# A change to a kernel

A Trainium2 kernel in raw Bass. Each change is traced through the code before it is run; then its result is given, and at the end why.

## The inputs

From the reference program:

~~~python
kernel_name = 'mk_audio_tower_d1_tok_audfeat256_r4_e2b839'
~~~

The reference program's inputs, by name, type and shape:

~~~text
x: float32 [64, 1, 10240]
L0_tok_conv0_w: float32 [128, 1, 10]
L0_tok_conv0_b: float32 [128]
L0_tok_conv1_w: float32 [128, 128, 8]
L0_tok_conv1_b: float32 [128]
L0_tok_conv2_w: float32 [128, 128, 4]
L0_tok_conv2_b: float32 [128]
L0_tok_conv3_w: float32 [128, 128, 4]
L0_tok_conv3_b: float32 [128]
L0_tok_n0_w: float32 [128]
L0_tok_n0_b: float32 [128]
L0_tok_n1_w: float32 [128]
L0_tok_n1_b: float32 [128]
L0_tok_n2_w: float32 [128]
L0_tok_n2_b: float32 [128]
L0_tok_n3_w: float32 [128]
L0_tok_n3_b: float32 [128]
L0_tok_n4_w: float32 [128]
L0_tok_n4_b: float32 [128]
L0_tok_mlp_w1: float32 [128, 512]
L0_tok_mlp_b1: float32 [512]
L0_tok_mlp_w2: float32 [512, 512]
L0_tok_mlp_b2: float32 [512]
L0_tok_mlp_w3: float32 [512, 1]
L0_tok_mlp_b3: float32 [1]
L0_attn_Wq: float32 [64, 64]
L0_attn_bq: float32 [64]
L0_attn_Wk: float32 [64, 64]
L0_attn_bk: float32 [64]
L0_attn_Wv: float32 [64, 64]
L0_attn_bv: float32 [64]
L0_ffn_route_id: int32 [64]
L0_ffn_Wi: float32 [128, 64]
L0_ffn_bi: float32 [128]
L0_ffn_Wr: float32 [2, 16, 128, 128]
L0_ffn_br: float32 [2, 16, 128]
L0_ffn_Ws: float32 [2, 1, 128, 128]
L0_ffn_bs: float32 [2, 1, 128]
L0_ffn_Wo: float32 [64, 128]
L0_ffn_bo: float32 [64]
~~~

## The kernel

This version passes the check below. Parts that the changes do not touch are left out, as marked.

~~~python
from contextlib import ExitStack
import concourse.bass as bass
from concourse import mybir
F32 = mybir.dt.float32
F32R = mybir.dt.float32r
BF16 = mybir.dt.bfloat16
I32 = mybir.dt.int32
ALU = mybir.AluOpType
ACT = mybir.ActivationFunctionType
AX = mybir.AxisListType
P = 128
B = 64
L = 10240
EPS = 1e-5
TEMP = 1e-5
T0, T1, T2, T3 = 2048, 512, 256, 128
K0, STR0 = 10, 5
LPAD = L + 6
GS = 4
NG = B // GS
HALF = T0 // 2
XW = STR0 * (HALF - 1) + K0 + 0
NTAP = K0 + 1
# ... lines 24 to 34 left out
EW = P + 1
D = 64
CB, CG, CN = 0, 3, 6
CG4, CN4, CM1, CM2, CW3, CBQ, CBK, CBI = 9, 10, 11, 15, 19, 23, 24, 25
NCOLS = 26
FAR = 1e30
W = 4
# ... lines 42 to 53 left out
FULL = conv_tiles(LOOP_FROM)
FULLN = norm_tiles(LOOP_FROM)
def before(g, tiles, full_from):
# ... lines 57 to 67 left out
def waits_behind(eng, sem, count, *others):
    others = [(s, c if isinstance(c, int) else eng.compute_val(c)) for s, c in others]
    eng.wait_ge(sem, count)
    for s, c in others:
        until(eng, s, c)
def each_iteration(eng, step, before_last=None):
# ... lines 74 to 82 left out
CHUNKS = 4
CH = HALF // CHUNKS
# ... lines 85 to 103 left out
def has(g, what):
    if not isinstance(g, int):
        return True
    return {"conv1": g < NG, "conv2": 0 <= g - 1 < NG, "conv3": 0 <= g - 2 < NG, "next": g + 1 < NG,
            "batch": 0 <= g - 1 and g <= LAST}[what]
def tiles_of(g, tiles, full):
    return tiles(g) if isinstance(g, int) else full
def audio_kernel(nc, a, out):
    with ExitStack() as ctx:
        F = ctx.enter_context(nc.sbuf_tensor("F", [P, B * T3], F32))
# ... lines 114 to 126 stand in the diff
    with ExitStack() as ctx:
        def sb(name, shape, dt=F32, at=None):
            return (at or ctx).enter_context(nc.sbuf_tensor(name, shape, dt))
        def sem(name):
            return outer.enter_context(nc.semaphore(name))
        convs = ctx.enter_context(ExitStack())
# ... lines 133 to 168 left out
        with ExitStack() as cv:
# ... lines 170 to 176 left out
            N = sb("N", [P, NRING, T1], F32, cv)
            AF = sb("AF", [P, NRING, T1], F32, cv)
        scratch = nc.dram_tensor("scratch", (ROWS, B * T0), BF16, kind="Internal").ap()
# ... lines 180 to 190 left out
        turned = sem("turned")
# ... lines 192 to 233 left out
        block = ctx.enter_context(nc.Block())
        @block.sync
        def _(sp):
            sp.dma_start(wraw[:, :, :], a["wconv"]).then_inc(w_in, 16)
            x = a["xpad"]
            halves = bass.AP(x.tensor, x.offset, [(LPAD, B), (STR0 * HALF, 2), (1, XW)])
            sp.dma_start(xs[:, :], halves).then_inc(x_in, 16)
            sp.wait_ge(tg_clear, 1)
            sp.wait_ge(gram_act, 1)
            for t in range(0, BLK, 2):
                sp.dma_start(TG[STR0 * t:STR0 * t + K0, t, :], Gs[0:K0, :]).then_inc(tg_in, 16)
            bias_row = Gs[K0:K0 + 1, :].unsqueeze(1).broadcast_to([1, BLK, NTAP])
            sp.dma_start(TG[BW:BW + 1, :, :], bias_row).then_inc(tg_in, 16)
            sp.wait_ge(ones_set, 2)
            for i in range(3 * NTAP, ROWS):
                sp.dma_start(scratch[i, :].rearrange("(p t) -> p t", p=P), ones_bf[:, :]).then_inc(ones_out, 16)
            for m in range(CHUNKS * NTAP):
                c, k = divmod(m, NTAP)
                sp.wait_ge(low_ready, m + 1)
                dst = scratch[k:3 * NTAP:NTAP, :].rearrange("i (p c t) -> c p i t", p=P, c=CHUNKS)[c]
                sp.dma_start(dst, S[:, m % SR, :, :]).then_inc(rows_out[m % SR], 16)
            sp.wait_ge(ones_out, 16 * (ROWS - 3 * NTAP))
            for i in range(SR):
                sp.wait_ge(rows_out[i], 16 * len(range(i, CHUNKS * NTAP, SR)))
            def load(clip, slot):
                for q in range(3):
                    src = scratch[:, bass.ds(clip * T0, T0)]
                    sp.dma_start(R[ROWS * q:ROWS * (q + 1), slot, :], src).then_inc(r_in[slot], 16)
            for s in range(4):
                load(s, s)
            with sp.Fori(0, NG - 1) as i:
                for s in range(4):
                    sp.wait_ge(conv0_done, i * 16 + (4 * s + 4))
                    load(i * 4 + (4 + s), s)
            sp.wait_ge(conv0_done, B * 4)
            for dst, name in ((raw1, "mlp1"), (raw2, "mlp2")):
                sp.dma_start(dst, a[name]).then_inc(mlp_in, 16)
        @block.gpsimd
        def _(pool):
            pool.wait_ge(x_in, 16)
            W = STEP_T * STR0
            def stage(i):
                for d in range(2):
                    waits_behind(pool, x_in, 16, (turned, i * 2 + (d - 1)))
                    nc.gpsimd.tensor_copy(xst[:, d, 0:W + 5], xs[:, bass.ds(i * (2 * W) + d * W, W + 5)]).then_inc(staged, 1)
# ... lines 279 to 284 left out
            def borders0(clip, slot):
                waits_behind(pool, x_in, 16, (h0_low, clip * 4 + 4), (conv1_done, clip - 1))
# ... lines 287 to 290 left out
            def square(g, par, n, tile):
# ... lines 292 to 296 left out
                nc.gpsimd.tensor_tensor(sqf[:, :], y, y, ALU.mult).then_inc(sq_done, 1)
# ... lines 298 to 311 left out
            def step(g, par):
                tiles = tiles_of(g, conv_tiles, FULL)
                norms = tiles_of(g, norm_tiles, FULLN)
                if has(g, "conv1"):
                    for s in range(3):
                        borders0(g * 4 + (s + 1), (s + 1) % 2)
                        square(g, par, s, tiles[s])
                first = 3 if has(g, "conv1") else 0
                squares = [lambda n=n: square(g, par, n, tiles[n]) for n in range(first, len(tiles))]
                edges = [lambda n=n: borders(g, n, norms[n]) for n in range(len(norms))]
                for f in edges[:2]:
                    f()
                if has(g, "conv1"):
                    order = edges[2:4] + squares[:1] + edges[4:]
                    if has(g, "next"):
                        order += [lambda: borders0(g * 4 + 4, 0)]
                    order += squares[1:]
                else:
                    order = edges[2:] + squares
                for work in order:
                    work()
            each_iteration(pool, step)
        @block.scalar
        def _(act):
# ... lines 336 to 355 left out
            def roots(c):
                act.wait_ge(inv_ready, c + 1)
                part = slice(c * CH, (c + 1) * CH)
# ... lines 359 to 371 left out
            def centre(g, par, n, tile):
# ... lines 373 to 375 left out
                src = CONV[bank_of(tile)]
# ... lines 377 to 380 left out
                bias = bc[:, level - 1:level]
# ... lines 382 to 384 left out
            def relu(g, par, n, tile):
# ... lines 386 to 389 left out
                src = N[:, slot, :]
                if level == 3:
                    dst = F[:, bass.ds((g - 3) * (GS * T3), GS * T3)]
                elif level == 1:
                    src = src.rearrange("p (q r) -> p r q", r=2)
                    dst = AF[:, slot, :].rearrange("p (r q) -> p r q", r=2)
                else:
                    src = src.rearrange("p (s q r) -> p r s q", r=2, s=2)
                    dst = AF[:, slot, :].rearrange("p (r s q) -> p r s q", r=2, s=2)
                if level != 3:
                    until(act, al_done, splits_before(g) + max(n - NRING + 1, 0))
                nc.scalar.activation(dst, src, ACT.Relu, scale=cols[:, CG + level - 1:CG + level],
                                     bias=cols[:, CN + level - 1:CN + level]).then_inc(relu_done, 1)
# ... lines 403 to 405 left out
            def step(g, par):
                tiles = tiles_of(g, conv_tiles, FULL)
                norms = tiles_of(g, norm_tiles, FULLN)
                conv1 = has(g, "conv1")
                if conv1:
                    for s in range(2):
                        for r in range(4):
                            relu0(g * 4 + (s + 1), (s + 1) % 2, r)
                        centre(g, par, s, tiles[s])
                if has(g, "batch"):
                    act.wait_ge(iv_done, g * 4)
                    until(act, parts_done, g * 5 - 8)
                    nc.scalar.activation(rs[:, :], iv[:, :], ACT.Sqrt).then_inc(rs_done, 1)
                if conv1:
                    for r in range(4):
                        relu0(g * 4 + 3, 1, r)
                    centre(g, par, 2, tiles[2])
                relus = [lambda n=n: relu(g, par, n, norms[n]) for n in range(len(norms))]
                centres = [lambda n=n: centre(g, par, n, tiles[n]) for n in range(3 if conv1 else 0, len(tiles))]
                ahead = [lambda r=r: relu0(g * 4 + 4, 0, r) for r in range(4)] if conv1 and has(g, "next") else []
                if conv1:
                    order = relus[:4] + centres[:1] + ahead[:1] + relus[4:5] + ahead[1:2] + relus[5:6] + centres[1:2] \
                        + relus[6:] + ahead[2:] + centres[2:]
                else:
                    order = relus + centres
                for work in order:
                    work()
            each_iteration(act, step)
        @block.vector
        def _(dve):
# ... lines 436 to 495 left out
            def inverse(c):
                part = slice(c * CH, (c + 1) * CH)
# ... lines 498 to 524 left out
            def split(g, par, n, tile):
# ... lines 526 to 531 left out
                if level == 1:
                    src = AF[:, slot, :].rearrange("p (r q) -> p r q", r=2)
                    hi, lo = (A1[:, part, :, s, 1:T2 + 1] for part in range(2))
                    until(dve, conv2_done, (g - 1) * 2)
                else:
                    src = AF[:, slot, :].rearrange("p (r s q) -> p r s q", r=2, s=2)
# ... lines 538 to 544 left out
            def step(g, par):
# ... lines 546 to 590 left out
            def split_weights():
# ... lines 592 to 597 left out
                nc.vector.tensor_tensor(W3[:, :, 1], w3, W3[:, :, 0].bitcast(F32), ALU.subtract).then_inc(wsetup, 1)
# ... lines 599 to 601 left out
        def _(pe):
            pe.wait_ge(c0_in, 16)
            pe.wait_ge(ones_set, 1)
            nc.tensor.matmul(bank[4][:, 0:NTAP], onesC[:, :], c0[:, :], start=True, stop=True).then_inc(gram_steps, 1)
            pe.wait_ge(gram_steps, 2)
            nc.tensor.matmul(bank[5][0:NTAP, 0:NTAP], c0c[:, :], c0c[:, :], start=True, stop=True).then_inc(gram_steps, 1)
# ... lines 608 to 611 left out
            def turn(i, d):
                waits_behind(pe, const_in, 80, (staged, i * 2 + (d + 1)), (xt0_ready, i * 2 + (d - 1)))
# ... lines 614 to 616 left out
                mm.then_inc(turned, 1)
# ... lines 618 to 660 left out
            def conv_small(g, level, s, fill):
# ... lines 662 to 664 left out
                first, buf, w = (8, A1, T2) if level == 2 else (12, A2, T3)
                dst = CONV[bank_of(tile)]
# ... lines 667 to 705 left out
            def step(g, par):
# ... lines 707 to 756 left out
            each_iteration(pe, step)
MLP_ORDER = ((2, 0), (1, 0), (1, 1), (2, 1), (1, 2), (1, 3), (2, 2), (2, 3))
PASSES = ((0, 0), (0, 1), (1, 0))
def mlp_order(i):
    return [t for t in MLP_ORDER if t[0] == 2 or not isinstance(i, int) or i + 1 < NG]
def mlp_before(i):
    return i * 8 + KC
def mlp_steps(eng, step):
    step(0, 0)
    step(1, 1)
    with eng.Fori(1, NG // 2 - 1) as i:
        for d in range(2):
# ... lines 769 to 775 stand in the diff
        def sb(name, shape, dt=F32):
            return ctx.enter_context(nc.sbuf_tensor(name, shape, dt))
        def sem(name):
            return outer.enter_context(nc.semaphore(name))
# ... lines 780 to 784 left out
        Lrow = sb("Lrow", [2, B * T3])
        mlp_setup = sem("mlp_setup")
        f_high = sem("f_high")
        f_low = sem("f_low")
        z_sums = sem("z_sums")
        z_gelu = sem("z_gelu")
        z_high = sem("z_high")
# ... lines 792 to 805 stand in the diff
                act.wait_ge(z_sums, n + 1)
                until(act, z_low, n - 3)
                b = CM1 + m if layer == 1 else CM2 + m
                nc.scalar.activation(Z[:, at, :], bank[at][:, :], ACT.Gelu, bias=cols[:, b:b + 1]).then_inc(z_gelu, 1)
            def logits(i, par):
                act.wait_ge(logit_sums, i * KC + KC)
                nc.scalar.activation(Lrow[:, bass.ds(i * DM, DM)], bank[4 + par][0:2, :], ACT.Copy).then_inc(logit_rows, 1)
            for m in range(KC):
                gelu(m, m, 1, m)
# ... lines 815 to 820 stand in the diff
            logits(NG - 1, (NG - 1) % 2)
        @block.vector
        def _(dve):
            def split_f(i, par):
                nc.vector.tensor_copy(Fp[:, par, 0, :], F[:, bass.ds(i * DM, DM)]).then_inc(f_high, 1)
                dve.wait_ge(f_high, i + 1)
                nc.vector.tensor_tensor(Fp[:, par, 1, :], F[:, bass.ds(i * DM, DM)], Fp[:, par, 0, :].bitcast(F32),
                                        ALU.subtract).then_inc(f_low, 1)
            def split_z(n, at, hi, lo):
# ... lines 830 to 832 left out
                nc.vector.tensor_tensor(lo, Z[:, at, :], hi.bitcast(F32), ALU.subtract).then_inc(z_low, 1)
# ... lines 834 to 836 left out
            nc.vector.tensor_tensor(W2[:, 1], raw2, W2[:, 0].bitcast(F32), ALU.subtract).then_inc(mlp_setup, 1)
# ... lines 838 to 840 left out
            def step(i, par):
                for j, (layer, m) in enumerate(mlp_order(i)):
                    n = mlp_before(i) + j
                    if layer == 1:
                        split_z(n, j % KC, Z1[:, 1 - par, 0, m, :], Z1[:, 1 - par, 1, m, :])
# ... lines 846 to 851 stand in the diff
        @block.tensor
        def _(pe):
            def chunk(n, at, layer, m, par):
                until(pe, z_gelu, n - 3)
                k = 0
                depth = 1 if layer == 1 else KC
                for kc in range(depth):
                    for w, x in PASSES:
# ... lines 860 to 863 left out
                        mm = nc.tensor.matmul(bank[at][:, :], lhs, rhs, start=(k == 0), stop=(k == 3 * depth - 1))
# ... lines 865 to 878 left out
            def step(i, par):
                order = mlp_order(i)
                for j, (layer, m) in enumerate(order):
                    n = mlp_before(i) + j
                    if j == 0:
                        pe.wait_ge(z_low, KC if isinstance(i, int) and i == 0 else i * 8 + 2)
                    if (layer, m) == (1, 0):
                        pe.wait_ge(f_low, i + 2)
                    chunk(n, j % KC, layer, m, par if layer == 2 else 1 - par)
                    if j == 0 and not (isinstance(i, int) and i == 0):
# ... lines 889 to 906 stand in the diff
        wi = sb("wi", [P, P])
# ... lines 908 to 925 stand in the diff
        sd = sb("sd", [P, W, 3, 3, GS])
        Xn = sb("Xn", [P, W, 2, P])
        H0 = sb("H0", [P, W, GS, D])
        Xc = sb("Xc", [P, W, 2, GS, D])
        Xa = sb("Xa", [P, W, 2, GS, D])
# ... lines 931 to 935 left out
        psum_ = sb("prob_sums", [P, W, 2, GS])
        PT = sb("PT", [P, W, GS, P])
        H1 = sb("H1", [P, W, GS, D])
        H1b = sb("H1b", [P, W, GS, D])
# ... lines 940 to 954 stand in the diff
        stats = [sem(f"stats{i}") for i in range(3)]
        moments = [sem(f"moments{i}") for i in range(3)]
        var_eps = [sem(f"var_eps{i}") for i in range(3)]
        root = [sem(f"root{i}") for i in range(3)]
# ... lines 959 to 978 left out
        h1_ready = sem("h1_ready")
# ... lines 980 to 982 left out
        experts_in = [sem(f"experts_in{h}") for h in range(W)]
        out_done = sem("out_done")
        o_ready = sem("o_ready")
        stored = [sem(f"stored{h}") for h in range(W)]
# ... lines 987 to 993 stand in the diff
        def each_round(eng, steps, behind_first=None):
            one = rounds(steps)
            one(0, ("attention",))
            if behind_first:
                behind_first()
            with eng.Fori(1, ROUNDS) as k:
                one(k, ("attention", "experts"))
            one(ROUNDS, ("experts",))
        def att(h):
            return bank[h]
        def exp(h):
            return bank[W + h]
# ... lines 1006 to 1013 stand in the diff
                sp.dma_start(dst, a[name]).then_inc(tail_in, 16)
            sp.wait_ge(experts_sum, 3)
            def fetch(k, h):
                sp.wait_ge(hidden_ready[2], k * W + (h + 1))
                for c in range(GS):
                    e = sp.value_load(route[0:1, bass.ds(k * (W * GS) + (h * GS + c), 1)], min_val=0, max_val=NE - 1)
                    for l in range(2):
                        sp.dma_start(GW[:, h, c, l, :], wx[:, l, bass.ds(e, 1), :].rearrange("p o w -> p (o w)"))\
                            .then_inc(experts_in[h], 16)
            with sp.Fori(0, NG // W) as k:
                for h in range(W):
                    fetch(k, h)
                for h in range(W):
                    sp.wait_ge(o_ready, k * W + (h + 1))
                    dst = out[bass.ds(k * (W * GS) + h * GS, GS)].rearrange("b c d -> c b d")
                    sp.dma_start(dst, O[:, h]).then_inc(stored[h], 16)
            for h in range(W):
# ... lines 1031 to 1078 stand in the diff
                    .then_inc(ft_ready, 1)
            def root_of(norm, n):
                def f(q, h):
                    act.wait_ge(var_eps[norm], q + 1)
                    nc.scalar.activation(sd[:, h, norm, 1, 0:n], sd[:, h, norm, 0, 0:n], ACT.Sqrt).then_inc(root[norm], 1)
                return f
            def first(q, h):
                act.wait_ge(norm_turned[0], q + 1)
                nc.scalar.activation(H0[:, h].rearrange("p b n -> p (b n)"), att(h)[:, 0:GS * D], ACT.Relu,
                                     scale=cols[:, CG4:CG4 + 1], bias=cols[:, CN4:CN4 + 1]).then_inc(h0_ready, 1)
            def turned(i):
                def f(q, h):
                    act.wait_ge(norm_turned[1 + i], q + 1)
                    nc.scalar.activation(XT[:, h, i].rearrange("p a c -> p (a c)"), (att, exp)[i](h)[:, 0:2 * P], ACT.Copy)\
                        .then_inc(xt_ready[i], 1)
                return f
            def queries_keys(q, h):
                act.wait_ge(qk_done, q + 1)
                for i, b in ((0, CBQ), (1, CBK)):
                    nc.scalar.activation(QK[:, h, i].rearrange("p a c -> p (a c)"), att(h)[:, i * 2 * P:(i + 1) * 2 * P],
                                         ACT.Identity, bias=cols[:, b:b + 1]).then_inc(qk_ready, 1)
            def probs(q, h):
                act.wait_ge(shift_ready, q + 1)
                for c in range(GS):
                    nc.scalar.activation(PR[:, h, c, :], att(h)[:, c * P:(c + 1) * P], ACT.Exp, scale=D ** -0.5,
                                         bias=mx[:, h, 1, c:c + 1], accum_out=psum_[:, h, 0, c:c + 1])\
# ... lines 1105 to 1109 left out
            def hidden0(q, h):
                act.wait_ge(hidden_done[0], q + 1)
                nc.scalar.activation(HF[:, h, 0].rearrange("p b c -> p (b c)"), exp(h)[:, :], ACT.Relu,
                                     bias=cols[:, CBI:CBI + 1]).then_inc(hidden_ready[0], 1)
            def hidden(l):
                def f(q, h):
                    act.wait_ge(hidden_done[1 + l], q + 1)
                    for c in range(GS):
                        clip = (c % 2) * 2 + c // 2
                        ins = nc.scalar.activation(HF[:, h, 1 + l, c, :], exp(h)[:, c * P:(c + 1) * P], ACT.Relu,
                                                   bias=GW[:, h, clip, l, P:EW])
# ... lines 1121 to 1143 stand in the diff
                    for j in range(n):
                        nc.vector.bn_stats(st[:, h, norm, j, :], src(h, j)).then_inc(stats[norm], 1)
                def aggr(q, h):
                    waits_behind(dve, tail_in, 128, (stats[norm], q * n + n))
                    for j in range(n):
                        nc.vector.bn_aggr(mv[:, h, norm, j, :], st[:, h, norm, j, :]).then_inc(moments[norm], 1)
                def eps(q, h):
                    dve.wait_ge(moments[norm], q * n + n)
                    nc.vector.tensor_scalar(sd[:, h, norm, 0, 0:n], mv[:, h, norm, 0:n, 1], unbias, EPS, ALU.mult, ALU.add)\
                        .then_inc(var_eps[norm], 1)
                def inv(q, h):
                    dve.wait_ge(root[norm], q + 1)
                    nc.vector.reciprocal(sd[:, h, norm, 2, 0:n], sd[:, h, norm, 1, 0:n]).then_inc(invroot[norm], 1)
                return [stat, aggr, eps, inv]
            def norm_pooled(q, h):
                dve.wait_ge(invroot[0], q + 1)
                for j in range(2):
                    nc.vector.tensor_scalar(Xn[:, h, j, :], att(h)[:, j * P:(j + 1) * P], mv[:, h, 0, j, 0:1],
                                            sd[:, h, 0, 2, j:j + 1], ALU.subtract, ALU.mult).then_inc(normed[0], 1)
            def layer_norm(i, src):
                def centre(q, h):
                    nc.vector.tensor_tensor(Xc[:, h, i], src(h), mv[:, h, 1 + i, :, 0:1].broadcast_to([P, GS, D]),
                                            ALU.subtract).then_inc(centred[i], 1)
# ... lines 1167 to 1173 left out
            def values(q, h):
                dve.wait_ge(qkv_done, q + 1)
                nc.vector.tensor_tensor(Vt[:, h], att(h)[:, 0:2 * P].rearrange("p (a c) -> p a c", a=2),
                                        bv[:, :].unsqueeze(1).broadcast_to([P, 2, P]), ALU.add).then_inc(v_ready, 1)
# ... lines 1178 to 1181 left out
            def shift(q, h):
                dve.wait_ge(max_done, q + 1)
                nc.vector.tensor_scalar(mx[:, h, 1, :], mx[:, h, 0, :], -D ** -0.5, None, ALU.mult).then_inc(shift_ready, 1)
            def inv_sums(q, h):
                dve.wait_ge(probs_ready, q * GS + GS)
                nc.vector.reciprocal(psum_[:, h, 1, :], psum_[:, h, 0, :]).then_inc(inv_sum, 1)
            def residual(q, h):
# ... lines 1189 to 1193 left out
                ins.then_inc(h1_ready, 1)
            def with_bias(q, h):
                dve.wait_ge(h1_ready, q + (1 + W))
                nc.vector.tensor_tensor(H1b[:, h], H1[:, h], bo[:, :].unsqueeze(1).broadcast_to([P, GS, D]), ALU.add)\
                    .then_inc(h1b_ready, 1)
            def outputs(q, h):
# ... lines 1200 to 1202 left out
                nc.vector.tensor_tensor(O[:, h].rearrange("p b d -> p (b d)"), exp(h)[:, 0:GS * D],
                                        H1b[:, h].rearrange("p b d -> p (b d)"), ALU.add).then_inc(o_ready, 1)
            def sum_experts():
                dve.wait_ge(tail_in, 128)
                for l in range(2):
                    nc.vector.tensor_tensor(wx[:, l], wx[:, l], wsh[:, l, :].unsqueeze(1).broadcast_to([P, NE, EW]), ALU.add)\
# ... lines 1209 to 1211 left out
                nc.vector.tensor_tensor(mats, mats, ident[:, :].unsqueeze(1).broadcast_to([P, 2 * NE, P]), ALU.add)\
                    .then_inc(experts_sum, 1)
            n0 = moments_of(0, 2, lambda h, j: att(h)[:, j * P:(j + 1) * P], pooled, P / (P - 1))
            n1 = moments_of(1, GS, lambda h, j: H0[:, h, j, :], h0_ready, 1.0)
            n2 = moments_of(2, GS, lambda h, j: H1[:, h, j, :], h1_ready, 1.0)
# ... lines 1217 to 1232 stand in the diff
                for c in range(GS):
                    mm = nc.tensor.transpose(att(h)[:, c * P:(c + 1) * P], Fs[:, h, c, :], ident[:, :])
                mm.then_inc(f_turned, 1)
            def pool_time(q, h):
                pe.wait_ge(ft_ready, q + 1)
                pe.wait_ge(wm_ready, q + 1)
                for c in range(GS):
                    pair, one = divmod(c, 2)
                    mm = nc.tensor.matmul(att(h)[one * D:(one + 1) * D, pair * P:(pair + 1) * P], WM[:, h, c, :],
                                          FT[:, h, c, :], start=True, stop=True)
                mm.then_inc(pooled, 1)
            def turn_pooled(q, h):
# ... lines 1245 to 1248 left out
            def turn_normed(i):
                def f(q, h):
                    pe.wait_ge(normed[1 + i], q + 1)
                    for j in range(2):
                        src = Xa[:, h, i, 2 * j:2 * j + 2, :].rearrange("p b d -> p (b d)")
                        mm = nc.tensor.transpose((att, exp)[i](h)[:, j * P:(j + 1) * P], src, ident[:, :])
                    mm.then_inc(norm_turned[1 + i], 1)
                return f
# ... lines 1257 to 1269 left out
            def scores(one):
                def f(q, h):
                    if one == 0:
                        pe.wait_ge(v_ready, q + 1)
                    else:
                        pe.wait_ge(half_scores, q + 1)
                    r = slice(one * D, (one + 1) * D)
                    for pair in range(2):
                        c = 2 * pair + one
                        mm = nc.tensor.matmul(att(h)[:, c * P:(c + 1) * P], QK[r, h, 0, pair, :], QK[r, h, 1, pair, :],
                                              start=True, stop=True)
                    mm.then_inc((half_scores, scores_done)[one], 1)
                return f
            def turn_probs(q, h):
# ... lines 1284 to 1287 left out
            def attend(q, h):
# ... lines 1289 to 1295 left out
            def hidden0(one):
                def f(q, h):
                    if one == 0:
                        pe.wait_ge(xt_ready[1], q + 1)
                    else:
                        pe.wait_ge(half_hidden, q + 1)
                    r = slice(one * D, (one + 1) * D)
                    nc.tensor.matmul(exp(h)[:, one * 2 * P:(one + 1) * 2 * P], wi[r, :],
                                     XT[r, h, 1].rearrange("p a c -> p (a c)"), start=True, stop=True)\
                        .then_inc((half_hidden, hidden_done[0])[one], 1)
                return f
            def hidden(l):
                def f(q, h):
                    pe.wait_ge(hidden_ready[l], q + 1)
                    if l == 0:
                        fetched(q, h)
                    for c in range(GS):
                        clip = (c % 2) * 2 + c // 2
                        mm = nc.tensor.matmul(exp(h)[:, c * P:(c + 1) * P], GW[:, h, clip, l, 0:P],
                                              HF[:, h, l, c, :], start=True, stop=True)
                    mm.then_inc(hidden_done[1 + l], 1)
                return f
            def outputs(q, h):
                pe.wait_ge(hidden_ready[2], q + (1 + W))
                for c in range(GS):
                    clip = (c % 2) * 2 + c // 2
                    mm = nc.tensor.matmul(exp(h)[:, clip * D:(clip + 1) * D], HF[:, h, 2, c, :], wo[:, :], start=True,
                                          stop=True)
                mm.then_inc(out_done, 1)
# ... lines 1325 to 1333 stand in the diff
def bank_of(tile):
    return 2 if tile[0] == 3 else tile[1] % 2
def left_before(g, n):
    bank = bank_of(tiles_of(g, conv_tiles, FULL)[n])
    for back in range(4):
        tiles = FULL if not isinstance(g, int) else conv_tiles(g - back) if g >= back else []
        for m in reversed(range(n if back == 0 else len(tiles))):
            if bank_of(tiles[m]) == bank:
                return convs_before(g - back) + (m + 1)
    return 0
def late(g):
    return [t for t in tiles_of(g, conv_tiles, FULL) if t[0] != 1] if not isinstance(g, int) or g >= 0 else []
# ... lines 1346 to 1355 left out
def patches(xs, i, d):
    w = STEP_T * STR0
    first = xs[:, bass.ds(i * (2 * w) + d * w, w + STR0)]
    return bass.AP(first.tensor, first.offset, [(XW, P), (STR0, STEP_T), (1, K0)])
def kernel(**x):
# ... lines 1361 to 1367 left out
    rows = np.zeros((K0ROWS, 2, P), f)
    kind = np.zeros((K0ROWS, 4), f)
    for q in range(3):
        for part in range(3):
# ... lines 1372 to 1397 left out
    arrays.update({
        "mlp1": x["tok_mlp_w1"], "mlp2": x["tok_mlp_w2"].reshape(KC, P, DM).transpose(1, 0, 2),
        "b3": np.repeat(x["tok_mlp_b3"][:, None], B, 0),
        "iota": np.tile(np.append(np.arange(D), FAR).astype(f), (P, 1)),
# ... lines 1402 to 1415 left out
~~~

## The check

Each version is built for the chip and then run in the instruction-level simulator with its race detector on. The run must end, and the outputs must be finite and agree with the reference within bounds. A version can fail by a data race, a semaphore race, a deadlock, NaN or inf, wrong values, a read of memory that it has not written, or a refusal by the build. The simulator fills memory that was never written with NaN and refuses most reads of bytes that still belong to an earlier tile.

## Change 1, to the kernel above

~~~diff
--- before.py
+++ after.py
@@ -114,13 +114,20 @@
         cols = ctx.enter_context(nc.sbuf_tensor("cols", [P, NCOLS], F32))
         ident = ctx.enter_context(nc.sbuf_tensor("ident", [P, P], F32))
         LG = ctx.enter_context(nc.sbuf_tensor("LG", [B, 2, T3], F32))
+        b3 = ctx.enter_context(nc.sbuf_tensor("b3", [B, 1], F32))
+        iota = ctx.enter_context(nc.sbuf_tensor("iota", [P, D + 1], F32))
+        csT = ctx.enter_context(nc.sbuf_tensor("csT", [P, B, 2], F32))
+        WM = ctx.enter_context(nc.sbuf_tensor("WM", [P, W, GS, D], F32))
+        wm_ready = ctx.enter_context(nc.semaphore("wm_ready"))
+        halves = [Half(nc, ctx, i) for i in range(2)]
+        shared = (LG, b3, iota, csT, WM, wm_ready, halves)
         bank = [ctx.enter_context(nc.psum_tensor(f"bank{i}", [P, 512], F32)) for i in range(8)]
         with ExitStack() as mlp:
             weights = [mlp.enter_context(nc.sbuf_tensor(*x)) for x in
                        (("R", [P, 4, T0], BF16), ("W1", [P, 2, DM], F32R), ("W3", [P, KC, P], F32R))]
             convolutions(nc, a, ctx, bank, F, cols, ident, weights)
-            importance_mlp(nc, ctx, bank, F, cols, LG, weights)
-        pool_attend_experts(nc, a, ctx, bank, F, cols, ident, LG, out)
+            importance_mlp(nc, a, ctx, bank, F, cols, ident, shared, weights)
+        pool_attend_experts(nc, a, ctx, bank, F, cols, ident, shared, out)
 def convolutions(nc, a, outer, bank, F, cols, ident, mlp_weights):
     R, W1, W3 = mlp_weights
     raw1, raw2 = raw_weights(R)
@@ -769,7 +776,70 @@
             step(i * 2 + d, d)
     step(NG - 2, 0)
     step(NG - 1, 1)
-def importance_mlp(nc, outer, bank, F, cols, LG, weights):
+class Half:
+    def __init__(self, nc, ctx, i):
+        self.rows = slice(i * B // 2, (i + 1) * B // 2)
+        self.logits_in, self.steps, self.turned, self.ready = (
+            ctx.enter_context(nc.semaphore(f"{name}{i}")) for name in ("logits_in", "imp_steps", "cs_turned", "csT_ready"))
+def importance_buffers(sb):
+    return sb("imp", [B, T3]), sb("impn", [B, T3]), sb("isum", [B, 2]), sb("ones", [B, T3]), sb("cs", [B, T3 + 1])
+def importance_prepare(nc, half, buffers):
+    imp, impn, isum, ones, cs = buffers
+    nc.gpsimd.memset(ones[half.rows, :], 1.0).then_inc(half.steps, 1)
+    nc.gpsimd.memset(cs[half.rows, 0:1], 0.0).then_inc(half.steps, 1)
+def importance_add(nc, dve, half, buffers, LG):
+    imp, impn, isum, ones, cs = buffers
+    r = half.rows
+    dve.wait_ge(half.logits_in, 32)
+    nc.vector.tensor_tensor(impn[r, :], LG[r, 0, :], LG[r, 1, :], ALU.add).then_inc(half.steps, 1)
+def importance_sigmoid(nc, act, half, buffers, b3):
+    imp, impn, isum, ones, cs = buffers
+    act.wait_ge(half.steps, 3)
+    nc.scalar.activation(imp[half.rows, :], impn[half.rows, :], ACT.Sigmoid, bias=b3[half.rows, :])\
+        .then_inc(half.steps, 1)
+def importance_cumulate(nc, dve, half, buffers):
+    imp, impn, isum, ones, cs = buffers
+    r = half.rows
+    dve.wait_ge(half.steps, 4)
+    nc.vector.tensor_scalar(impn[r, :], imp[r, :], TEMP, None, ALU.add).then_inc(half.steps, 1)
+    dve.wait_ge(half.steps, 5)
+    nc.vector.tensor_reduce(isum[r, 0:1], impn[r, :], AX.X, ALU.add).then_inc(half.steps, 1)
+    dve.wait_ge(half.steps, 6)
+    nc.vector.reciprocal(isum[r, 1:2], isum[r, 0:1]).then_inc(half.steps, 1)
+    dve.wait_ge(half.steps, 7)
+    nc.vector.tensor_scalar(imp[r, :], impn[r, :], isum[r, 1:2], float(D), ALU.mult, ALU.mult).then_inc(half.steps, 1)
+    dve.wait_ge(half.steps, 8)
+    nc.vector.tensor_tensor_scan(cs[r, 1:T3 + 1], ones[r, :], imp[r, :], 0.0, ALU.mult, ALU.add).then_inc(half.steps, 1)
+def importance_turn(nc, pe, half, buffers, ident, banks):
+    imp, impn, isum, ones, cs = buffers
+    r = half.rows
+    pe.wait_ge(half.steps, 9)
+    for s in range(2):
+        nc.tensor.transpose(banks[s][:, 0:B // 2], cs[r, 1 - s:1 - s + T3], ident[r, r]).then_inc(half.turned, 1)
+def importance_out(nc, act, half, csT, banks):
+    act.wait_ge(half.turned, 2)
+    for s in range(2):
+        nc.scalar.activation(csT[:, half.rows, s], banks[s][:, 0:B // 2], ACT.Copy).then_inc(half.ready, 1)
+def pooling_weights(nc, pool, half, shared, E, steps, before, q, h, free=None):
+    LG, b3, iota, csT, WM, wm_ready, halves = shared
+    E1, E2, E3 = E
+    c = csT[:, bass.ds(q * GS, GS), :].rearrange("p b s -> p (b s)")
+    shape = [P, 2 * GS, D + 1]
+    nc.gpsimd.tensor_tensor(E1[:, :, :], c.unsqueeze(2).broadcast_to(shape),
+                            iota[:, :].unsqueeze(1).broadcast_to(shape), ALU.subtract).then_inc(steps, 1)
+    waits_behind(pool, half.ready, 2, (steps, before + 1))
+    nc.gpsimd.tensor_scalar(E2[:, :, :], E1[:, :, :], FAR, 0.0, ALU.min, ALU.max).then_inc(steps, 1)
+    pool.wait_ge(steps, before + 2)
+    nc.gpsimd.tensor_tensor(E3[:, :, :, :].rearrange("p b s n -> p (b s) n"), E2[:, :, 0:D], E2[:, :, 1:D + 1],
+                            ALU.subtract).then_inc(steps, 1)
+    pool.wait_ge(steps, before + 3)
+    if free:
+        free()
+    nc.gpsimd.tensor_tensor(WM[:, h], E3[:, :, 0, :], E3[:, :, 1, :], ALU.subtract).then_inc(wm_ready, 1)
+def pooling_buffers(sb):
+    return sb("E1", [P, 2 * GS, D + 1]), sb("E2", [P, 2 * GS, D + 1]), sb("E3", [P, GS, 2, D])
+def importance_mlp(nc, a, outer, bank, F, cols, ident, shared, weights):
+    LG, b3, iota, csT, WM, wm_ready, halves = shared
     R, W1, W3 = weights
     raw1, raw2 = raw_weights(R)
     with ExitStack() as ctx:
@@ -792,14 +862,27 @@
         z_low = sem("z_low")
         logit_sums = sem("logit_sums")
         logit_rows = sem("logit_rows")
-        logits_in = sem("logits_in")
+        imp_in = sem("imp_in")
+        wm_steps = sem("wm_steps_mlp")
+        half, buffers, E = halves[0], importance_buffers(sb), pooling_buffers(sb)
         block = ctx.enter_context(nc.Block())
         @block.sync
         def _(sp):
-            sp.wait_ge(logit_rows, NG)
-            for r in range(2):
-                sp.dma_start(LG[:, r, :], Lrow[r:r + 1, :].rearrange("p (b t) -> p b t", b=B)).then_inc(logits_in, 16)
-            sp.wait_ge(logits_in, 32)
+            for dst, name in ((b3[:, :], "b3"), (iota[:, :], "iota")):
+                sp.dma_start(dst, a[name]).then_inc(imp_in, 16)
+            for i, hf in enumerate(halves):
+                sp.wait_ge(logit_rows, (i + 1) * NG // 2)
+                for r in range(2):
+                    src = Lrow[r:r + 1, i * B // 2 * T3:(i + 1) * B // 2 * T3].rearrange("p (b t) -> p b t", t=T3)
+                    sp.dma_start(LG[hf.rows, r, :], src).then_inc(hf.logits_in, 16)
+            sp.wait_ge(halves[1].logits_in, 32)
+        @block.gpsimd
+        def _(pool):
+            importance_prepare(nc, half, buffers)
+            pool.wait_ge(imp_in, 32)
+            pool.wait_ge(half.ready, 2)
+            for q in range(W):
+                pooling_weights(nc, pool, half, shared, E, wm_steps, q * 3, q, q)
         @block.scalar
         def _(act):
             def gelu(n, at, layer, m):
@@ -815,6 +898,11 @@
             def step(i, par):
                 for j, (layer, m) in enumerate(mlp_order(i)):
                     gelu(mlp_before(i) + j, j % KC, layer, m)
+                    if isinstance(i, int) and (i, j) == (NG - 2, 3):
+                        act.wait_ge(imp_in, 32)
+                        importance_sigmoid(nc, act, half, buffers, b3)
+                    if isinstance(i, int) and (i, j) == (NG - 1, 1):
+                        importance_out(nc, act, half, csT, bank[6:8])
                     if j == 1 and not (isinstance(i, int) and i == 0):
                         logits(i - 1, 1 - par)
             mlp_steps(act, step)
@@ -846,6 +934,10 @@
                     else:
                         until(dve, logit_sums, i * KC + (m - 3))
                         split_z(n, j % KC, Z2[:, 0, m, :], Z2[:, 1, m, :])
+                    if isinstance(i, int) and (i, j) == (NG - 2, 1):
+                        importance_add(nc, dve, half, buffers, LG)
+                    if isinstance(i, int) and (i, j) == (NG - 2, 6):
+                        importance_cumulate(nc, dve, half, buffers)
                 if not isinstance(i, int) or i + 2 < NG:
                     split_f(i + 2, par)
             mlp_steps(dve, step)
@@ -889,18 +981,20 @@
                         logits(i - 1, 1 - par, 3)
                     elif layer == 2 and m > 0:
                         logits(i, par, m - 1)
+                    if isinstance(i, int) and (i, j) == (NG - 1, 0):
+                        importance_turn(nc, pe, half, buffers, ident, bank[6:8])
             mlp_steps(pe, step)
             logits(NG - 1, (NG - 1) % 2, 3)
-def pool_attend_experts(nc, a, outer, bank, F, cols, ident, LG, out):
+def pool_attend_experts(nc, a, outer, bank, F, cols, ident, shared, out):
     with ExitStack() as ctx:
         def sb(name, shape, dt=F32):
             return ctx.enter_context(nc.sbuf_tensor(name, shape, dt))
         def sem(name):
             return outer.enter_context(nc.semaphore(name))
+        LG, b3, iota, csT, WM, wm_ready, halves = shared
+        half, buffers, E = halves[1], importance_buffers(sb), pooling_buffers(sb)
         ROUNDS = NG // W
         route = sb("route", [1, B], I32)
-        b3 = sb("b3", [B, 1])
-        iota = sb("iota", [P, D + 1])
         wattn = sb("wattn", [P, 3, P])
         bv = sb("bv", [P, P])
         bo = sb("bo", [P, D])
@@ -908,18 +1002,8 @@
         wo = sb("wo", [P, D])
         wx = sb("wx", [P, 2, NE, EW])
         wsh = sb("wsh", [P, 2, EW])
-        imp = sb("imp", [B, T3])
-        impn = sb("impn", [B, T3])
-        isum = sb("isum", [B, 2])
-        ones = sb("ones", [B, T3])
-        cs = sb("cs", [B, T3 + 1])
-        csT = sb("csT", [P, B, 2])
         Fs = sb("Fs", [P, W, GS, T3])
         zero = sb("zero", [P, 2 * GS])
-        E1 = sb("E1", [P, 2 * GS, D + 1])
-        E2 = sb("E2", [P, 2 * GS, D + 1])
-        E3 = sb("E3", [P, GS, 2, D])
-        WM = sb("WM", [P, W, GS, D])
         FT = sb("FT", [P, W, GS, P])
         st = sb("st", [P, W, 3, GS, 6])
         mv = sb("mv", [P, W, 3, GS, 2])
@@ -940,15 +1024,10 @@
         GW = sb("GW", [P, W, GS, 2, EW])
         HF = sb("HF", [P, W, 3, GS, P])
         O = sb("O", [P, W, GS, D])
-        imp_in = sem("imp_in")
         tail_in = sem("tail_in")
         experts_sum = sem("experts_sum")
-        imp_steps = sem("imp_steps")
-        cs_turned = sem("cs_turned")
-        csT_ready = sem("csT_ready")
         f_staged = sem("f_staged")
         wm_steps = sem("wm_steps")
-        wm_ready = sem("wm_ready")
         f_turned = sem("f_turned")
         ft_ready = sem("ft_ready")
         pooled = sem("pooled")
@@ -987,7 +1066,9 @@
         def rounds(steps):
             def one(k, parts):
                 for part, step in steps:
-                    if part in parts:
+                    if part == "once" and isinstance(k, int) and k == 0:
+                        step()
+                    elif part in parts:
                         for h in range(W):
                             step((k if part == "attention" else k - 1) * W + h, h)
             return one
@@ -1006,8 +1087,6 @@
         block = ctx.enter_context(nc.Block())
         @block.sync
         def _(sp):
-            for dst, name in ((b3[:, :], "b3"), (iota[:, :], "iota")):
-                sp.dma_start(dst, a[name]).then_inc(imp_in, 16)
             for dst, name in ((wattn[:, :, :], "attn"), (bv[:, :], "bv"),
                               (bo[:, :], "bo"), (wi[:, :], "wi"), (wo[:, :], "wo"), (wx[:, :, :, :], "wr"),
                               (wsh[:, :, :], "ws"), (route[:, :], "route")):
@@ -1031,48 +1110,32 @@
                 sp.wait_ge(stored[h], (ROUNDS + 1) * 16)
         @block.gpsimd
         def _(pool):
-            nc.gpsimd.memset(ones[:, :], 1.0).then_inc(imp_steps, 1)
-            nc.gpsimd.memset(cs[:, 0:1], 0.0).then_inc(imp_steps, 1)
-            nc.gpsimd.memset(E3[:, :, :, :], 0.0).then_inc(h1_ready, W)
+            importance_prepare(nc, half, buffers)
+            nc.gpsimd.memset(H0[:, :, 0, 0:1], 0.0).then_inc(h1_ready, W)
             for h in range(W):
                 nc.gpsimd.memset(O[:, h, 0, 0:1], 0.0).then_inc(stored[h], 16)
             nc.gpsimd.memset(Fs[:, :, 0, 0:1], 0.0).then_inc(f_turned, W)
-            nc.gpsimd.memset(WM[:, :, 0, 0:1], 0.0).then_inc(pooled, W)
+            nc.gpsimd.memset(FT[:, :, 0, 0:1], 0.0).then_inc(pooled, W)
             nc.gpsimd.memset(HF[:, :, 0, 0, 0:1], 0.0).then_inc(hidden_ready[2], W)
             nc.gpsimd.memset(zero[:, :], 0.0).then_inc(wm_steps, 1)
-            pool.wait_ge(csT_ready, 2)
             pool.wait_ge(wm_steps, 1)
-            pool.wait_ge(imp_in, 32)
             def stage(q, h):
                 pool.wait_ge(f_turned, q + 1)
                 src = F[:, bass.ds(q * DM, DM)].rearrange("p (b t) -> p b t", b=GS)
                 nc.gpsimd.tensor_tensor(Fs[:, h], src, zero[:, 0:GS].unsqueeze(2).broadcast_to([P, GS, T3]), ALU.add)\
                     .then_inc(f_staged, 1)
             def weights(q, h):
-                c = csT[:, bass.ds(q * GS, GS), :].rearrange("p b s -> p (b s)")
-                shape = [P, 2 * GS, D + 1]
-                nc.gpsimd.tensor_tensor(E1[:, :, :], c.unsqueeze(2).broadcast_to(shape),
-                                        iota[:, :].unsqueeze(1).broadcast_to(shape), ALU.subtract).then_inc(wm_steps, 1)
-                waits_behind(pool, csT_ready, 2, (wm_steps, q * 3 + 2))
-                nc.gpsimd.tensor_scalar(E2[:, :, :], E1[:, :, :], 0.0, None, ALU.max).then_inc(wm_steps, 1)
-                pool.wait_ge(wm_steps, q * 3 + 3)
-                nc.gpsimd.tensor_tensor(E3[:, :, :, :].rearrange("p b s n -> p (b s) n"), E2[:, :, 0:D], E2[:, :, 1:D + 1],
-                                        ALU.subtract).then_inc(wm_steps, 1)
-                pool.wait_ge(wm_steps, q * 3 + 4)
-                pool.wait_ge(pooled, q + 1)
-                nc.gpsimd.tensor_tensor(WM[:, h], E3[:, :, 0, :], E3[:, :, 1, :], ALU.subtract).then_inc(wm_ready, 1)
-            with pool.Fori(0, ROUNDS) as k:
+                pooling_weights(nc, pool, half, shared, E, wm_steps, q * 3 + (1 - 3 * W), q, h,
+                                lambda: pool.wait_ge(pooled, q + 1))
+            for h in range(W):
+                stage(h, h)
+            pool.wait_ge(half.ready, 2)
+            with pool.Fori(1, ROUNDS) as k:
                 for step in (stage, weights):
                     for h in range(W):
                         step(k * W + h, h)
         @block.scalar
         def _(act):
-            act.wait_ge(imp_steps, 3)
-            act.wait_ge(imp_in, 32)
-            nc.scalar.activation(imp[:, :], impn[:, :], ACT.Sigmoid, bias=b3[:, :]).then_inc(imp_steps, 1)
-            act.wait_ge(cs_turned, 2)
-            for s in range(2):
-                nc.scalar.activation(csT[:, :, s], bank[s][:, 0:B], ACT.Copy).then_inc(csT_ready, 1)
             def features(q, h):
                 act.wait_ge(f_turned, q + (1 + W))
                 nc.scalar.activation(FT[:, h], att(h)[:, :].rearrange("p (b c) -> p b c", b=GS), ACT.Copy)\
@@ -1121,23 +1184,14 @@
                     ins.then_inc(hidden_ready[1 + l], 1)
                 return f
             A, E = "attention", "experts"
-            each_round(act, [(A, features), (A, root_of(0, 2)), (E, root_of(2, GS)), (A, first), (E, turned(1)),
+            each_round(act, [(A, features), (A, root_of(0, 2)),
+                             ("once", lambda: importance_sigmoid(nc, act, half, buffers, b3)),
+                             (E, root_of(2, GS)), (A, first),
+                             ("once", lambda: importance_out(nc, act, half, csT, bank[6:8])), (E, turned(1)),
                              (A, root_of(1, GS)), (E, hidden0), (A, turned(0)), (A, queries_keys), (E, hidden(0)),
                              (E, hidden(1)), (A, probs), (A, probs_t)])
         @block.vector
         def _(dve):
-            nc.vector.tensor_tensor(impn[:, :], LG[:, 0, :], LG[:, 1, :], ALU.add).then_inc(imp_steps, 1)
-            dve.wait_ge(imp_steps, 4)
-            nc.vector.tensor_scalar(impn[:, :], imp[:, :], TEMP, None, ALU.add).then_inc(imp_steps, 1)
-            dve.wait_ge(imp_steps, 5)
-            nc.vector.tensor_reduce(isum[:, 0:1], impn[:, :], AX.X, ALU.add).then_inc(imp_steps, 1)
-            dve.wait_ge(imp_steps, 6)
-            nc.vector.reciprocal(isum[:, 1:2], isum[:, 0:1]).then_inc(imp_steps, 1)
-            dve.wait_ge(imp_steps, 7)
-            nc.vector.tensor_scalar(imp[:, :], impn[:, :], isum[:, 1:2], float(D), ALU.mult, ALU.mult).then_inc(imp_steps, 1)
-            dve.wait_ge(imp_steps, 8)
-            nc.vector.tensor_tensor_scan(cs[:, 1:T3 + 1], ones[:, :], imp[:, :], 0.0, ALU.mult, ALU.add)\
-                .then_inc(imp_steps, 1)
             def moments_of(norm, n, src, ready, unbias):
                 def stat(q, h):
                     dve.wait_ge(ready, q + (1 if norm == 1 else 1 + W))
@@ -1217,16 +1271,14 @@
             c1, s1 = layer_norm(0, lambda h: H0[:, h])
             c2, s2 = layer_norm(1, lambda h: H1[:, h])
             A, E = "attention", "experts"
-            each_round(dve, [(E, n2[0]), (A, n0[0]), (E, n2[1]), (A, n0[1]), (A, n0[2]), (E, n2[2]), (A, n0[3]), (A, norm_pooled),
+            each_round(dve, [(E, n2[0]), (A, n0[0]),
+                             ("once", lambda: importance_add(nc, dve, half, buffers, LG)), (E, n2[1]), (A, n0[1]), (A, n0[2]), (E, n2[2]), (A, n0[3]), (A, norm_pooled),
+                             ("once", lambda: importance_cumulate(nc, dve, half, buffers)),
                              (E, c2), (E, n2[3]), (E, s2), (A, n1[0]), (A, n1[1]), (A, n1[2]), (A, c1), (A, n1[3]), (A, s1),
                              (E, with_bias), (A, values), (A, maxima), (A, shift), (E, outputs), (A, inv_sums),
                              (A, residual)], sum_experts)
         @block.tensor
         def _(pe):
-            pe.wait_ge(imp_steps, 9)
-            for s in range(2):
-                nc.tensor.transpose(bank[s][:, 0:B], cs[:, 1 - s:1 - s + T3], ident[0:B, 0:B]).then_inc(cs_turned, 1)
-            pe.wait_ge(csT_ready, 2)
             def turn_features(q, h):
                 pe.wait_ge(h1_ready, q + 1)
                 pe.wait_ge(f_staged, q + 1)
@@ -1325,9 +1377,12 @@
             def fetched(q, h):
                 pe.wait_ge(experts_in[h], (q + -h) * (2 * GS * 16 // W) + 2 * GS * 16)
             A, E = "attention", "experts"
-            each_round(pe, [(A, turn_features), (A, pool_time), (A, turn_pooled), (E, turn_normed(1)), (E, hidden0(0)),
+            each_round(pe, [(A, turn_features), (A, pool_time), (A, turn_pooled),
+                            ("once", lambda: importance_turn(nc, pe, half, buffers, ident, bank[6:8])),
+                            (E, turn_normed(1)), (E, hidden0(0)),
                             (E, hidden0(1)), (A, turn_normed(0)), (A, queries_keys), (E, hidden(0)), (A, values),
-                            (A, scores(0)), (A, scores(1)), (E, hidden(1)), (E, outputs), (A, turn_probs), (A, attend)])
+                            (A, scores(0)), (A, scores(1)), (E, hidden(1)), (E, outputs), (A, turn_probs), (A, attend)],
+                       lambda: pe.wait_ge(half.ready, 2))
 def raw_weights(R):
     flat = R[:, :, :].bitcast(F32).rearrange("p s t -> p (s t)")
     return flat[:, 0:DM], flat[:, DM:DM + KC * DM].rearrange("p (k n) -> p k n", k=KC)
~~~

### Trace

1. Hunks in order.
- `audio_kernel`: `b3`, `iota`, `csT`, `WM`, `wm_ready` and two `Half` objects (four semaphores each) now live for the whole kernel.
- Helpers: the importance chain is cut into prepare/add/sigmoid/cumulate/turn/out on rows 0:32 or 32:64; `pooling_weights` replaces the inline weights.
- MLP block: `imp_in`, `wm_steps_mlp`, half 0's buffers and E1..E3; the SP DMAs are split by half; a gpsimd body is added; calls sit at (14,1), (14,3), (14,6), (15,0), (15,1); banks 6 and 7 are used.
- Tail: half 1 runs as "once" steps; memset targets move to `H0` and `FT`; the pool loop starts at 1; PE waits for `half.ready` after round 0.

2. Space. The conv phase gains 4 + 260 + 512 + 4096 = 4872 bytes per partition. Its other sizes (NRING, S, TG and more) are left out, so no total can be formed. The MLP phase also gains imp, impn, ones 512 each, isum 8, cs 516, E1 and E2 2080 each, E3 2048: 8268 bytes. Visible there are F 32768, R 16384, Lrow 32768, with some buffers left out. The tail holds the same tensors as before, plus nothing new. The conv growth stays an open, unprovable risk.

3. Logits DMA. SP waits `logit_rows` 8, then reads `Lrow[r, 0:4096]`. ACT writes row block i at columns i*512. After 8 increments blocks 0..7 are complete, and blocks 8..15 start at column 4096, so reads and later writes are disjoint. The second half waits 16. Each half has its own `logits_in`, reaching 32 after both DMAs, and DVE waits for the full 32. As the Trainium skill's DMA page says, only a full count means all data landed; no other DMA shares the count.

4. Steps semaphore of half 0. Pool adds 2 by memsets and DVE adds 1 in `importance_add`. The sigmoid waits 3, which needs all three. The sigmoid makes 4, then DVE 5, 6, 7, 8, 9, each behind its wait. `impn` is overwritten after wait 4, so behind the sigmoid's read. `ones` and `cs[:,0]` are covered by 3. PE waits 9. No other increment can meet any of these waits.

5. MLP deadlock question. DVE at (14,1) waits for SP, which needs `logits(7)`; ACT issues that in step 8. ACT at (14,3) waits for steps 3, set by DVE at (14,1). DVE at (14,6) needs `z_gelu` of j=6 first; ACT gets there after the sigmoid, which needs nothing later than (14,1). PE at (15,0) waits 9, which DVE's (14,6) supplies; that needs only PE's chunk (14,6). ACT at (15,1) waits `turned` 2, issued by PE before chunk (15,1). `mlp_order(14)` has 8 entries, so j=6 exists; `mlp_order(15)` has the four layer-2 entries, so j=0 and 1 exist. No cycle.

6. Banks in the MLP. Gelu chunks use `at` = j % 4, so banks 0..3; logits use 4 + par, banks 4 and 5. Banks 6 and 7 belong only to `importance_turn` and `importance_out`, ordered by `turned` 2. The transposes take `cs[0:32, 1-s:1-s+128]` and write [128, 32]. Columns 1..128 and 0..127 of `cs` are both written, by the scan and the memset.

7. Half 1's operands. All of `LG`, `impn`, `imp`, `isum`, `ones`, `cs`, `b3` start at partition 32, so no two-quadrant DVE input arises. `ident[32:64, 32:64]` is an identity at the same partitions as `cs`. Different row tiles on one bank are the danger the PSUM page names. Banks 6 and 7 are `exp(2)` and `exp(3)`; expert steps are absent from round 0, and PE waits `half.ready` 2 before the loop. The banks of `turn_probs` and `attend` are left out, but PE's later attention steps need `xt_ready[0]`, which ACT gives in `turned(0)` after `importance_out`. That closes it even if they used these banks.

8. `importance_out` writes `csT[:, rows, s]`, where `rows` slices the clip dimension, 32 elements, matching 32 columns in each bank. Shapes agree for both halves.

9. Pool weights in the MLP. Pool waits `imp_in` 32 and half 0's `ready` 2. For q=0 `before` = 0: E1 gives 1, E2 2, E3 3; q=3: 9 to 12. Clips 0..15 lie in half 0. Slots h=0..3 of `WM` are fresh, so `free` is not needed. `wm_ready` reaches 4. E1's rewrite follows the wait on E2, E2's follows the wait on E3. E3's next write follows the WM subtraction, with matching [P,4,64] partitions, and Pool's wait on the next E1 comes between them; each Q7 core serves its own 16 partitions, so no core reads another's bytes.

10. Tail pool. The `zero` memset makes `wm_steps` 1. For q=4 `before` = 12 + 1 - 12 = 1, and E1 brings 2 = before + 1. For q=15 `before` = 34, equal to 1 + 11*3. `wm_ready` becomes 5 at q=4, as `pool_time` wants q + 1. `pooled` starts at 4 and PE's q=0 makes 5, so `wait_ge(pooled, 5)` holds slot 0 until it was read. Clips 16..31 come from half 0, written before the block ended; clips 32..63 follow the wait on half 1's `ready`.

11. Adding `min` with `FAR` leaves values alone: the last column gives c - 1e30, then max 0 gives 0.

12. Moved memsets. `H0[:, :, 0, 0:1]` adds 4 to `h1_ready`; PE's `turn_features` waits for it, and ACT's `first` follows through norm_turned. `FT[:, :, 0, 0:1]` adds 4 to `pooled`. Could ACT's `features` write FT first? It needs `f_turned` 5, thus PE, thus `f_staged` 1, from a Pool instruction behind `pool.wait_ge(wm_steps, 1)`. That wait covers the later `zero` memset on the same queue, and each core finishes its own share in order. All cores have completed the zero memset, so all have completed FT.

13. Tail deadlock in round 0. DVE: `n0[0]`, add, aggr, eps, inv, `norm_pooled`, cumulate. ACT: features, root, sigmoid (needs steps 3), `first`, out. PE: `turn_pooled`, then turn (needs 9). `first` needs only `turn_pooled`; cumulate needs the sigmoid, already past. DVE's `n1[0]` needs `h0_ready`, set before `importance_out`. Pool's wait on `ready` lies after the four stages that round 0 needs. No cycle.

14. The "once" branch: k=0 runs the step; k a register or 4 falls to `part in parts`, which is false. The names `A, E = ...` are local to the ACT, DVE and PE bodies, so Pool's `E` is still the buffer tuple. Removed tail waits on `imp_in` are replaced by waits of ACT and Pool in the MLP block, ahead of its end. Names such as "imp" and "E1" are reused only after the first stack has closed; semaphores, which live on in `outer`, have distinct printed names.

15. Weighing: nothing printed races, stalls or changes values. The riskiest new access is half 1's transpose into banks 6 and 7 before expert work, closed by `lambda: pe.wait_ge(half.ready, 2)`. What remains is conv-phase space, 4872 bytes more. The forecast is a pass.

Verdict before the run: it passes the check (chance of passing: 83 in 100).

### Result

The version was refused by the build.

~~~text
ValueError: Tensor name 'imp' already used (TensorDebugInfo(tensor_name='imp', format='NC', shape=VecI64([64, 128])))
  line 130, in audio_kernel: pool_attend_experts(nc, a, ctx, bank, F, cols, ident, shared, out)
  line 995, in pool_attend_experts: half, buffers, E = halves[1], importance_buffers(sb), pooling_buffers(sb)
  line 785, in importance_buffers: return sb("imp", [B, T3]), sb("impn", [B, T3]), sb("isum", [B, 2]), sb("ones", [B, T3]), sb("cs", [B, T3 + 1])
  line 991, in sb: return ctx.enter_context(nc.sbuf_tensor(name, shape, dt))
~~~

## Trying a fix

The message says that the tensor name 'imp', shape [64, 128], is already used when `pool_attend_experts` calls `importance_buffers(sb)`. `importance_mlp` has run before it and made "imp" from the same literal. Closing its `ExitStack` gives back the bytes, not the name, so step 14's claim that reuse after closing is harmless is false. The call in `importance_mlp` set the fault off. "impn", "isum", "ones", "cs" and, through `pooling_buffers`, "E1", "E2" and "E3" repeat likewise, eight names in all. A repair can give one phase other names for all eight. The MLP phase is the place: the tail used these names in the passing version. A suffix added by a wrapper round `sb` there covers both helpers; shapes and lifetimes stay. The printed semaphore names are already distinct.

~~~diff
--- before.py
+++ after.py
@@ -865,5 +865,7 @@
         imp_in = sem("imp_in")
         wm_steps = sem("wm_steps_mlp")
-        half, buffers, E = halves[0], importance_buffers(sb), pooling_buffers(sb)
+        def early(name, shape):
+            return sb(name + "_mlp", shape)
+        half, buffers, E = halves[0], importance_buffers(early), pooling_buffers(early)
         block = ctx.enter_context(nc.Block())
         @block.sync
~~~

All eight MLP buffers get a "_mlp" name and the tail keeps its old ones, so no printed name repeats. The patch adds no bytes, waits or counts. The message came from the tail, after both earlier phases were traced, so their space likely fits; the tail holds the same tensors as before. What may still show is a race that the refusal hid, for instance around the moved `FT` memset, ordered only through Pool's queue. A pass is likely. Chance of passing: 82 in 100.

The patched version failed with a data race.

~~~text
RaceCondition: Serialization hazard (Pool instruction with Q7 core 0 writing SBUF partitions 32-47 then Pool instruction with Q7 core 2 writing SBUF partitions 32-47): the earlier instruction is Pool instruction #774 and engine Pool is only synchronized with Pool instructions through #772 when the current instruction issues; two Q7 cores both reading, or both writing, the same 16 SBUF partitions at the same time can corrupt data and hang the Pool engine (seen on trn2 hardware). Make the Pool engine wait for the earlier instruction's completion before it issues the current one.
Earlier instruction:
I-6978 :  PL Memset out=[dt.float32@cs_set+4128:[[129, 32], [1, 1]]] mode=Const constant=0  update:S[imp_steps1]++1
Current instruction:
I-6979 :  PL Memset out=[dt.float32@H0_set:[[1024, 128], [256, 4]]] mode=Const constant=0  update:S[h1_ready]+=4
~~~

### A second try, on top of the first

The first fault is gone: the build now passes, and a race that it hid shows. #774, the memset of `cs[half.rows, 0:1]`, runs with half 1's rows 32 to 63. Pool's cores are counted from the operand's start partition, so core 0 writes partitions 32-47. The memset of `H0[:, :, 0, 0:1]` starts at partition 0, so core 2 writes that range, and Pool is synchronized only through #772. Core 3 meets core 1 on 48-63, and the memset of `ones[half.rows, :]` before it has the same start. The change's split of rows in `importance_prepare` set this off. Half 0 starts at partition 0 and is free of it. The tail has to wait for both memsets before its first full-height instruction; `half.steps` at 2 counts exactly them.

~~~diff
--- before.py
+++ after.py
@@ -1114,4 +1114,5 @@
         def _(pool):
             importance_prepare(nc, half, buffers)
+            pool.wait_ge(half.steps, 2)
             nc.gpsimd.memset(H0[:, :, 0, 0:1], 0.0).then_inc(h1_ready, W)
             for h in range(W):
~~~

Both narrow memsets finish before any Pool instruction over all 128 partitions; every later printed Pool operand in the tail starts at 0. The wait needs only Pool's own work, so it cannot block. DVE's third increment of `half.steps` follows `n0[0]`, whose `pooled` count of 5 needs PE, thus `f_staged`, thus Pool past this wait, so it cannot fill the count early. A further hidden race later in the tail remains possible. Chance of passing: 83 in 100.

The patched version passed the check.

The runs confirm both causes: after the suffix the build passed, and after the wait the race was gone too. The passing run covers the two hunks together; the patched version was not run on a chip. The patch cures both faults and keeps the whole change. It gives up only Pool's overlap of the two narrow memsets with those that follow in the tail.

## Why change 1 failed

The first rule comes from the build's message: a literal name given to `nc.sbuf_tensor` as here, with only shape and dtype beside it, must be unique over the whole kernel, not only among open tensors. Before the change the eight names were made once, in the tail, which protected them.

The second fault needs a rule of its own. In a Pool compute instruction the Q7 cores are counted from the operand's start partition, so a partition has no fixed core. An operand at 32 and a later one at 0 put two cores on the same 16 partitions, and program order does not hold the second instruction back; the Trainium skill's GPSIMD page says that consecutive Pool instructions are no barrier between cores. That hazard is real on trn2.

Before the change `ones[:, :]` and `cs[:, 0:1]` started at partition 0, like the memset of `E3` behind them, so each core kept its partitions. With `half.rows` the start moved, and here a wait on completion restores the order.

On a chip. The build refuses this version, so no program exists and nothing reaches a chip.

The trace in hindsight. Step 14 went wrong. It saw the reuse and closed it: "Names such as "imp" and "E1" are reused only after the first stack has closed". That assumed that closing an `ExitStack` frees a name as well as its bytes, with no line or page behind it. Both helpers take only `sb`, with literal names, and in both phases `sb` allocates from the same `nc`. The change's own `wm_steps_mlp` and `f"{name}{i}"` hint at unique names without proving the rule for closed tensors.

The second fault was missed too. Step 7 noted that half 1's operands start at partition 32, but drew the consequence only for DVE and PE. Step 9's "each Q7 core serves its own 16 partitions" holds for its operands, which all start at 0; it does not carry over to the memsets of `ones` and `cs` in the tail. Step 12 looked at the memsets that follow them for order against ACT, not against the two before. So step 15's "nothing printed races" was false.

Step 15 called the conv space of step 2 all that remained. The patched version keeps those sizes and passes, so space was no fault. The recounted values in steps 3, 4 and 10 hold.

To carry over. When a change moves `nc.sbuf_tensor` calls with literal names into a helper called from two phases, list every name the helper creates and require it to be unique over the whole kernel, even if the first tensor's context has closed. When the helper also cuts Pool's operands by rows, compare each operand's start partition with those of the earlier Pool instructions that Pool has not yet waited for: where they differ and both instructions read, or both write, the same partitions, put a wait for completion between them.
